# Separate storage for the key norm factors in the final pair of the projection and rotation phase

A Trainium2 kernel in raw Bass, reviewed for correctness before it was run.

## The reference

~~~python
import numpy as np
import jax
import jax.numpy as jnp
def _softmax(x, axis=-1):
    return jax.nn.softmax(x, axis=axis)
def _gelu(x):
    return jax.nn.gelu(x, approximate=True)
def _silu(x):
    return jax.nn.silu(x)
def _sigmoid(x):
    return jax.nn.sigmoid(x)
def _layernorm(x, axis=-1, eps=1e-05):
    m = jnp.mean(x, axis=axis, keepdims=True)
    v = jnp.var(x, axis=axis, keepdims=True)
    return (x - m) / jnp.sqrt(v + eps)
def _scatter_add(tgt, idx, src, axis=0):
    return tgt.at[idx].add(src)
def _segment_sum(src, seg, n):
    return jax.ops.segment_sum(src, seg, n)
kernel_name = 'mk_cond_resid_d4_seqx_r4_e2dbf8'
def setup_inputs(seed: int=0):
    np.random.seed(seed)
    _w = jnp.asarray
    def _rec_inputs():
        import jax
        import jax.numpy as jnp
        _rk = jax.random.key(seed)
        x = -7.109e-05 + 0.9999 * jax.random.normal(jax.random.fold_in(_rk, 1), (64, 64, 512), jnp.float32)
        _lenS = 64 - jax.random.randint(jax.random.fold_in(_rk, 7), (64,), 0, max(1, 64 // 4) + 1, jnp.int32)
        _lenS2 = 64 - jax.random.randint(jax.random.fold_in(_rk, 8), (64,), 0, max(1, 64 // 4) + 1, jnp.int32)
        itok_B_1_198 = jax.random.randint(jax.random.fold_in(_rk, 11), (64,), 1, 199, jnp.int32)
        itok_Bx257_0_4111 = jax.random.randint(jax.random.fold_in(_rk, 12), (64, 257), 0, 1028, jnp.int32)
        itok_B_37_3939 = jax.random.randint(jax.random.fold_in(_rk, 13), (64,), 37, 985, jnp.int32)
        itok_B_0_15 = jax.random.randint(jax.random.fold_in(_rk, 14), (64,), 0, 16, jnp.int32)
        itok_B_0_6 = jax.random.randint(jax.random.fold_in(_rk, 15), (64,), 0, 7, jnp.int32)
        return (x, itok_B_1_198, itok_Bx257_0_4111, itok_B_37_3939, itok_B_0_15, itok_B_0_6)
    x, itok_B_1_198, itok_Bx257_0_4111, itok_B_37_3939, itok_B_0_15, itok_B_0_6 = _rec_inputs()
    def _L0_cond_setup():
        import jax, jax.numpy as jnp
        import numpy as np
        B, C, T = (128, 64, 512)
        S, D = (200, 64)
        key = jax.random.key(seed)
        k1, k2, k3 = jax.random.split(key, 3)
        x = jax.random.normal(k1, (B, C, T), dtype=jnp.float32)
        conditions = jax.random.randint(k2, (B,), 0, S, dtype=jnp.int64)
        weights = jax.random.normal(k3, (S, C, D), dtype=jnp.float32) / jnp.sqrt(jnp.float32(C))
        return {'x': x, 'conditions': conditions, 'weights': weights}
    _L0_cond_all = _L0_cond_setup()
    _L0_cond_in = {k: v for k, v in _L0_cond_all.items() if k in ('weights',)}
    del _L0_cond_all
    def _L1_cond_setup():
        import jax, jax.numpy as jnp
        import numpy as np
        H, G, HD = (8, 4, 64)
        GSZ = H // G
        BLOCK = 16
        WINDOW = 256
        SCALE = 256.0 ** (-0.5)
        EPS = 1e-06
        THETA = 10000.0
        B, T, D = (16, 4, 512)
        NBLK = 257
        def _rms(x, scale):
            var = jnp.mean(x * x, axis=-1, keepdims=True)
            return x * jax.lax.rsqrt(var + EPS) * (1.0 + scale)
        def _rope(x, pos):
            half = HD // 2
            inv = 1.0 / THETA ** (jnp.arange(half, dtype=jnp.float32) / half)
            ang = pos[:, :, None].astype(jnp.float32) * inv
            cos = jnp.cos(ang)[:, None, :, :]
            sin = jnp.sin(ang)[:, None, :, :]
            x1, x2 = (x[..., :half], x[..., half:])
            return jnp.concatenate([x1 * cos - x2 * sin, x2 * cos + x1 * sin], axis=-1)
        key = jax.random.key(seed)
        ks = jax.random.split(key, 10)
        inv_d = 1.0 / np.sqrt(D)
        return {'x': jax.random.normal(ks[0], (B, T, D), jnp.float32), 'Wq': jax.random.normal(ks[1], (H * HD, D), jnp.float32) * inv_d, 'Wk': jax.random.normal(ks[2], (G * HD, D), jnp.float32) * inv_d, 'Wv': jax.random.normal(ks[3], (G * HD, D), jnp.float32) * inv_d, 'Wo': jax.random.normal(ks[4], (D, H * HD), jnp.float32) * inv_d, 'q_norm_scale': jax.random.normal(ks[5], (HD,), jnp.float32) * 0.02, 'k_norm_scale': jax.random.normal(ks[6], (HD,), jnp.float32) * 0.02, 'k_blocks': jax.random.normal(ks[7], (B * NBLK, G, BLOCK, HD), jnp.float32), 'v_blocks': jax.random.normal(ks[8], (B * NBLK, G, BLOCK, HD), jnp.float32), 'block_tables': jnp.arange(B * NBLK, dtype=jnp.int32).reshape(B, NBLK), 'kv_lens': jax.random.randint(ks[9], (B,), 0, 1024, dtype=jnp.int32)}
    _L1_cond_all = _L1_cond_setup()
    _L1_cond_in = {k: v for k, v in _L1_cond_all.items() if k in ('Wq', 'Wk', 'Wv', 'Wo', 'q_norm_scale', 'k_norm_scale', 'k_blocks', 'v_blocks')}
    del _L1_cond_all
    def _L2_cond_setup():
        import jax, jax.numpy as jnp
        import numpy as np
        key = jax.random.key(seed)
        k1, k2, k3, k4 = jax.random.split(key, 4)
        B, S, IN, OUT, E = (64, 64, 512, 512, 16)
        bound = 1.0 / np.sqrt(IN)
        x = jax.random.normal(k1, (B, S, IN), dtype=jnp.float32)
        idx = jax.random.randint(k2, (B,), 0, E, dtype=jnp.int64)
        W = jax.random.uniform(k3, (E, IN, OUT), dtype=jnp.float32, minval=-bound, maxval=bound)
        b = jnp.full((E, OUT), 0.1, dtype=jnp.float32)
        return {'x': x, 'id': idx, 'W': W, 'b': b}
    _L2_cond_all = _L2_cond_setup()
    _L2_cond_in = {k: v for k, v in _L2_cond_all.items() if k in ('W', 'b')}
    del _L2_cond_all
    def _L3_cond_setup():
        import jax, jax.numpy as jnp
        import numpy as np
        B, T, D_IN, D_OUT = (16, 512, 512, 512)
        N_ADAPTERS, RANK = (8, 16)
        key = jax.random.key(seed)
        k_x, k_w, k_a, k_b, k_s, k_idx = jax.random.split(key, 6)
        x = jax.random.normal(k_x, (B, T, D_IN), dtype=jnp.float32)
        W = jax.random.normal(k_w, (D_OUT, D_IN), dtype=jnp.float32) * (1.0 / np.sqrt(D_IN))
        A = jax.random.normal(k_a, (N_ADAPTERS, RANK, D_IN), dtype=jnp.float32) * 0.02
        Bm = jax.random.normal(k_b, (N_ADAPTERS, D_OUT, RANK), dtype=jnp.float32) * 0.02
        scalings = jnp.ones((N_ADAPTERS,), dtype=jnp.float32)
        adapter_idx = jax.random.randint(k_idx, (B,), 0, N_ADAPTERS, dtype=jnp.int32)
        return {'x': x, 'W': W, 'A': A, 'Bm': Bm, 'scalings': scalings, 'adapter_idx': adapter_idx}
    _L3_cond_all = _L3_cond_setup()
    _L3_cond_in = {k: v for k, v in _L3_cond_all.items() if k in ('W', 'A', 'Bm', 'scalings')}
    del _L3_cond_all
    return {'x': x, 'itok_B_1_198': itok_B_1_198, 'itok_Bx257_0_4111': itok_Bx257_0_4111, 'itok_B_37_3939': itok_B_37_3939, 'itok_B_0_15': itok_B_0_15, 'itok_B_0_6': itok_B_0_6, 'L0_cond_weights': _L0_cond_in['weights'], 'L1_cond_Wq': _L1_cond_in['Wq'], 'L1_cond_Wk': _L1_cond_in['Wk'], 'L1_cond_Wv': _L1_cond_in['Wv'], 'L1_cond_Wo': _L1_cond_in['Wo'], 'L1_cond_q_norm_scale': _L1_cond_in['q_norm_scale'], 'L1_cond_k_norm_scale': _L1_cond_in['k_norm_scale'], 'L1_cond_k_blocks': _L1_cond_in['k_blocks'], 'L1_cond_v_blocks': _L1_cond_in['v_blocks'], 'L2_cond_W': _L2_cond_in['W'], 'L2_cond_b': _L2_cond_in['b'], 'L3_cond_W': _L3_cond_in['W'], 'L3_cond_A': _L3_cond_in['A'], 'L3_cond_Bm': _L3_cond_in['Bm'], 'L3_cond_scalings': _L3_cond_in['scalings']}
def reference(x, itok_B_1_198, itok_Bx257_0_4111, itok_B_37_3939, itok_B_0_15, itok_B_0_6, L0_cond_weights, L1_cond_Wq, L1_cond_Wk, L1_cond_Wv, L1_cond_Wo, L1_cond_q_norm_scale, L1_cond_k_norm_scale, L1_cond_k_blocks, L1_cond_v_blocks, L2_cond_W, L2_cond_b, L3_cond_W, L3_cond_A, L3_cond_Bm, L3_cond_scalings):
    import jax
    import jax.numpy as jnp
    def _L0_cond_ref(x, conditions, weights):
        import jax, jax.numpy as jnp
        import numpy as np
        B, C, T = (128, 64, 512)
        S, D = (200, 64)
        w = weights[conditions]
        return jnp.einsum('bct,bcd->bdt', x, w)
    def _L1_cond_ref(x, Wq, Wk, Wv, Wo, q_norm_scale, k_norm_scale, k_blocks, v_blocks, block_tables, kv_lens):
        import jax, jax.numpy as jnp
        import numpy as np
        H, G, HD = (8, 4, 64)
        GSZ = H // G
        BLOCK = 16
        WINDOW = 256
        SCALE = 256.0 ** (-0.5)
        EPS = 1e-06
        THETA = 10000.0
        B, T, D = (16, 4, 512)
        NBLK = 257
        def _rms(x, scale):
            var = jnp.mean(x * x, axis=-1, keepdims=True)
            return x * jax.lax.rsqrt(var + EPS) * (1.0 + scale)
        def _rope(x, pos):
            half = HD // 2
            inv = 1.0 / THETA ** (jnp.arange(half, dtype=jnp.float32) / half)
            ang = pos[:, :, None].astype(jnp.float32) * inv
            cos = jnp.cos(ang)[:, None, :, :]
            sin = jnp.sin(ang)[:, None, :, :]
            x1, x2 = (x[..., :half], x[..., half:])
            return jnp.concatenate([x1 * cos - x2 * sin, x2 * cos + x1 * sin], axis=-1)
        Bx, Tx, _ = x.shape
        q = jnp.einsum('btd,od->bto', x, Wq).reshape(Bx, Tx, H, HD).transpose(0, 2, 1, 3)
        k = jnp.einsum('btd,od->bto', x, Wk).reshape(Bx, Tx, G, HD).transpose(0, 2, 1, 3)
        v = jnp.einsum('btd,od->bto', x, Wv).reshape(Bx, Tx, G, HD).transpose(0, 2, 1, 3)
        q = _rms(q, q_norm_scale)
        k = _rms(k, k_norm_scale)
        pos = kv_lens[:, None] + jnp.arange(Tx, dtype=jnp.int32)
        q = _rope(q, pos)
        k = _rope(k, pos)
        slot = pos // BLOCK
        off = pos % BLOCK
        blk = jnp.take_along_axis(block_tables, slot, axis=1)
        k_blocks = k_blocks.at[blk, :, off, :].set(k.transpose(0, 2, 1, 3))
        v_blocks = v_blocks.at[blk, :, off, :].set(v.transpose(0, 2, 1, 3))
        k_all = k_blocks[block_tables].transpose(0, 2, 1, 3, 4).reshape(Bx, G, -1, HD)
        v_all = v_blocks[block_tables].transpose(0, 2, 1, 3, 4).reshape(Bx, G, -1, HD)
        S = k_all.shape[2]
        qg = q.reshape(Bx, G, GSZ, Tx, HD)
        scores = jnp.einsum('bghtd,bgsd->bghts', qg, k_all) * SCALE
        kpos = jnp.arange(S, dtype=jnp.int32)
        allowed = (kpos[None, None, :] <= pos[:, :, None]) & (kpos[None, None, :] > pos[:, :, None] - WINDOW)
        scores = jnp.where(allowed[:, None, None, :, :], scores, -jnp.inf)
        p = jax.nn.softmax(scores, axis=-1)
        o = jnp.einsum('bghts,bgsd->bghtd', p, v_all).reshape(Bx, H, Tx, HD)
        o = o.transpose(0, 2, 1, 3).reshape(Bx, Tx, H * HD)
        return jnp.einsum('bto,do->btd', o, Wo)
    def _L2_cond_ref(x, id, W, b):
        import jax, jax.numpy as jnp
        import numpy as np
        Wg = W[id]
        bg = b[id]
        out = jnp.einsum('bsi,bio->bso', x, Wg) + bg[:, None, :]
        return out
    def _L3_cond_ref(x, W, A, Bm, scalings, adapter_idx):
        import jax, jax.numpy as jnp
        import numpy as np
        B, T, D_IN, D_OUT = (16, 512, 512, 512)
        N_ADAPTERS, RANK = (8, 16)
        H = jnp.einsum('btd,od->bto', x, W)
        A_b = A[adapter_idx]
        B_b = Bm[adapter_idx]
        s_b = scalings[adapter_idx]
        xa = jnp.einsum('btd,brd->btr', x, A_b)
        delta = jnp.einsum('btr,bor->bto', xa, B_b)
        delta = jax.lax.stop_gradient(delta * s_b[:, None, None])
        return H + delta
    x = x + _L0_cond_ref(x, itok_B_1_198, L0_cond_weights)
    x = x + _L1_cond_ref(x, L1_cond_Wq, L1_cond_Wk, L1_cond_Wv, L1_cond_Wo, L1_cond_q_norm_scale, L1_cond_k_norm_scale, L1_cond_k_blocks, L1_cond_v_blocks, itok_Bx257_0_4111, itok_B_37_3939)
    x = x + _L2_cond_ref(x, itok_B_0_15, L2_cond_W, L2_cond_b)
    x = x + _L3_cond_ref(x, L3_cond_W, L3_cond_A, L3_cond_Bm, L3_cond_scalings, itok_B_0_6)
    return x
_drawn_inputs = setup_inputs
def setup_inputs(seed=0):
    import zlib
    import numpy as np
    out = dict(_drawn_inputs(seed))
    spreads = {'L2_cond_b': (0.10000000149011612, 0.6), 'L3_cond_scalings': (1.0, 0.6)}
    factors = {'L1_cond_Wk': 13.451,
     'L1_cond_q_norm_scale': 8.0,
     'L1_cond_k_norm_scale': 64.0,
     'L1_cond_k_blocks': 2.838,
     'L1_cond_Wv': 2.685}
    for name, (base, spread) in spreads.items():
        noise = np.random.default_rng([zlib.crc32(name.encode()), seed]).standard_normal(out[name].shape)
        drawn = base * np.exp(spread * noise) if base else spread * noise
        out[name] = jnp.asarray(drawn.astype(out[name].dtype))
    for name, factor in factors.items():
        out[name] = (out[name] * factor).astype(out[name].dtype)
    return out
~~~

## The kernel before

This version failed with a data race:

~~~text
RaceCondition: Single-core race (core 0)
WRITE(ri) without proper synchronization with prior op READ(ri) which is Pool instruction #157, but this WRITE is only synchronized with Pool instructions through #153.
Prior Instruction I-1707 :  PL TensorTensor wait:S[kv_out]>=480 out=[dt.float32@KVR_set:[[512, 128], [1, 256]]] in=[dt.float32@RT_set+512:[[768, 128], [1, 256]], dt.float32@ri_set+8:[[12, 128], [1, 4], [0, 64]]] op=AluOpType.mult  update:S[keys_rotated]++1
Current Instruction I-953 : DVE Reciprocal wait:S[deviation_ready]>=32 out=[dt.float32@ri_set+8:[[12, 128], [1, 4]]] in=[dt.float32@sd_set+8:[[12, 128], [1, 4]]]  update:S[norm_ready]++1
~~~

Parts that the change does not touch are left out, as marked.

~~~python
from contextlib import ExitStack
import concourse.bass as bass
from concourse import mybir
F32 = mybir.dt.float32
I32 = mybir.dt.int32
F32R = mybir.dt.float32r
BF16 = mybir.dt.bfloat16
ALU = mybir.AluOpType
ACT = mybir.ActivationFunctionType
AXX = mybir.AxisListType.X
NB, T, D = 64, 64, 512
PAIRS = NB // 2
P = 128
KC = D // P
H, G, HD = 8, 4, 64
GP = G // 2
BLOCK, NBLK, NPOOL = 16, 257, 4112
WINDOW = 256
SCALE = 256.0 ** -0.5
EPS = 1e-6
SLOTS = 21
SPAN = SLOTS * BLOCK
CH = SPAN // 3
NCH = 3
WSLOTS = 5
NW = NB * WSLOTS
SLOT_MAX = NBLK - SLOTS
RUNS, WRUNS = NBLK - SLOTS + 1, NBLK - WSLOTS + 1
MSPLIT = 512 // (2 * BLOCK)
A_MAX = (NBLK * BLOCK - T) - BLOCK * SLOT_MAX
MASKW = SPAN + A_MAX
BIG = float(1 << 17)
NEG = -1e30
KVW = 2 * G * HD
E, NA, RANK, S0 = 16, 8, 16, 200
BD_CLEARED = 3
IDENT_MADE = 5
N_CONST = 19
SPLACE = NB * SLOTS // 3
SPER = SLOTS // 3
SHIFTW = CH + (SPER - 1) * BLOCK
EARLY = 8
PI = 3.141592653589793
C1, C2 = 6.28125, 0.0019353071795864769
MAGIC = 12582912.0
# ... lines 46 to 60 left out
def exact_products(mm, out, pairs, start, stop):
    todo = [(l, r) for lh, ll, rh, rl in pairs for l, r in ((lh, rh), (lh, rl), (ll, rh))]
    for i, (l, r) in enumerate(todo):
        last = mm(out, l, r, start=start and i == 0, stop=stop and i == len(todo) - 1)
    return last
def build(nc, t, out):
    ctx = ExitStack()
    with ctx:
        def sb(name, shape, dt=F32):
            return ctx.enter_context(nc.sbuf_tensor(name, shape, dt))
        def sem(name):
            return ctx.enter_context(nc.semaphore(name))
        bank = [ctx.enter_context(nc.psum_tensor(f"bank{i}", [P, 512], F32)) for i in range(8)]
        x1_d = nc.dram_tensor("x1_scratch", [PAIRS, P, D], F32).ap()
        qt_d = nc.dram_tensor("qt_scratch", [PAIRS, P, D], F32).ap()
        kv_d = nc.dram_tensor("kv_scratch", [NB * T, KVW], F32).ap()
        tab_d = nc.dram_tensor("tab_scratch", [NB, SLOTS], F32).ap()
        tabw_d = nc.dram_tensor("tabw_scratch", [NB, WSLOTS], F32).ap()
        x_v = t["x"].rearrange("(n p) f -> n p f", p=P)
        kvd_v = kv_d.rearrange("(n p) f -> n p f", p=P)
        out_v = out.rearrange("(n p) f -> n p f", p=P)
        w0_v = t["w0"].rearrange("(s c) d -> s c d", c=T)
        w2_v = t["w2"].rearrange("(e p) f -> e p f", p=P)
        b2_v = t["b2"].unsqueeze(1).to_broadcast([E, T, D])
        ident = sb("ident", [P, P])
        mask = sb("mask", [P, MASKW])
        pm = sb("pm", [P, 1], I32)
        pmf = sb("pmf", [P, 1])
        idxT = sb("idxT", [CH, 2 * NCH, NB], I32)
        moff = sb("moff", [1, NB], I32)
        eid = sb("eid", [1, NB], I32)
        adapt = sb("adapt", [P, NB])
        KVE = sb("KVE", [CH, 2 * NCH * KVW])
        idxs_e = sb("idxs_e", [CH, 2, 2 * NCH], I32)
        QT = sb("QT", [P, 2, KC, T])
        NWL = KC * D * 2 + KC * P + D
        wlh = sb("wlh", [P, NWL], F32R)
        wll = sb("wll", [P, NWL], F32R)
        def late(tile, which):
            a, n = {"wo": (0, D), "w3": (KC * D, D), "a": (2 * KC * D, P), "b": (2 * KC * D + KC * P, D)}[which]
            k = 1 if which == "b" else KC
            return tile[:, a:a + k * n].rearrange("p (k n) -> p k n", k=k)
        s_const = sem("const_ready")
        s_small = sem("small_in")
        s_tabg = sem("page_numbers_in")
        s_posin = sem("positions_in")
        s_pass_pool = sem("pool_passed")
        s_pass_dve = sem("dve_passed")
        s_prep = sem("prep_step")
        s_wqkv = [sem(f"wqkv_in{k}") for k in range(KC)]
        s_wlate = sem("late_weights_in")
        s_tabout = sem("tables_out")
        s_tabin = sem("tables_back")
        s_cnt = sem("counts_ready")
        s_lw = sem("writers_ready")
        s_placed = sem("writers_placed")
        s_idx = sem("indices_ready")
        s_arg = sem("angles_ready")
        s_sin = sem("sines_ready")
        s_cond = sem("cond_in")
        s_ve = sem("values_out_of_psum")
        s_wqh = sem("wqkv_high")
        s_wq = sem("wqkv_split")
        s_wlh = sem("late_high")
        s_wl = sem("late_split")
        s_xth = sem("x1t_high")
        s_sum = sem("rotation_summed")
        s_rsum = sem("rotation_half")
        s_ri = sem("norm_ready")
        s_xin = sem("x_in")
        s_bd = sem("w0_block_ready")
        s_l0 = sem("l0_done")
        s_x1 = sem("x1_ready")
        s_xtp = sem("x1_turned")
        s_xt = sem("x1t_ready")
        s_qps = sem("q_done")
        s_kvps = sem("kv_done")
        s_qe = sem("q_copied")
        s_kve = sem("kv_copied")
        s_var = sem("variance_ready")
        s_sd = sem("deviation_ready")
        s_rope = sem("rope_step")
        s_qr = sem("rotated_ready")
        s_kr = sem("keys_rotated")
        s_qtp = sem("q_turned")
        s_qt = sem("qt_ready")
        s_x1o = sem("x1_out")
        s_qto = sem("qt_out")
        s_kvo = sem("kv_out")
        s_reg_e = [sem(f"gather_args{i}") for i in range(2)]
        s_old_e = [sem(f"kv_old{i}") for i in range(2)]
        s_new_e = [sem(f"kv_new{i}") for i in range(2)]
        pa = ExitStack()
        with pa:
            def sa(name, shape, dt=F32):
                return pa.enter_context(nc.sbuf_tensor(name, shape, dt))
            wlr = sa("wlr", [P, NWL])
            wqkv = wlr[:, 0:KC * 1024].rearrange("p (k n) -> p k n", k=KC)
            wqh = sa("wqh", [P, KC, 1024], F32R)
            wql = sa("wql", [P, KC, 1024], F32R)
            bd = sa("bd", [P, P])
            X = sa("X", [P, D])
            X1 = sa("X1", [P, D])
            XTH = sa("XTH", [P, KC, P], F32R)
            XTL = sa("XTL", [P, KC, P], F32R)
            QK = sa("QK", [P, H + G, HD])
            SQ = sa("SQ", [P, H + G, HD])
            RT = sa("RT", [P, H + G, HD])
            SW = sa("SW", [P, H + G, HD])
            KVR = sa("KVR", [P, KVW])
            QR = sa("QR", [P, H, HD])
            ss = sa("ss", [P, H + G])
            var = sa("var", [P, H + G])
            sd = sa("sd", [P, H + G])
            ri = sa("ri", [P, H + G])
            tab1 = sa("tab1", [P, 2, PAIRS, HD])
            tab2 = sa("tab2", [P, 2, PAIRS, HD])
            inv = sa("inv", [P, HD // 2])
            nsc = sa("nsc", [P, 2, HD])
            nscn = sa("nscn", [P, 2, HD])
            kvb = sa("kvb", [P, PAIRS], I32)
            cond = sa("cond", [1, NB], I32)
            pos = sa("pos", [P, PAIRS])
            trig = sa("trig", [P, 5, PAIRS, HD // 2])
            ang, tr, trk = trig[:, 0], trig[:, 1:3], trig[:, 3:5]
            kvi = sa("kvi", [NB, 1], I32)
            kvf = sa("kvf", [NB, 1])
            ti = sa("ti", [NB, 1], I32)
            si = sa("si", [NB, 1], I32)
            slot0 = sa("slot0", [NB, 1])
            slotw = sa("slotw", [NB, 1])
            rw = sa("rw", [NB, 1])
            kri = sa("kri", [1, NB], I32)
            krf = sa("krf", [1, NB])
            kr2 = sa("kr2", [1, NB], I32)
            kr3 = sa("kr3", [1, NB])
            i257 = sa("i257", [NB, NW], I32)
            f257 = sa("f257", [NB, NW])
            i80i = sa("i80i", [NB, WSLOTS * BLOCK], I32)
            u80 = sa("u80", [NB, WSLOTS * BLOCK])
            v80 = sa("v80", [NB, WSLOTS * BLOCK])
            c80 = sa("c80", [NB, WSLOTS, 2, BLOCK])
            uc = sa("uc", [NB, WSLOTS, 2, 2 * BLOCK], BF16)
            parts = sa("parts", [NB, NB * SLOTS], BF16)
            shiftf = sa("shiftf", [NB, SHIFTW])
            shift = sa("shift", [NB, SHIFTW], BF16)
            bco = sa("bco", [NB, 1], I32)
            bcf = sa("bcf", [NB, 1])
            mxi = sa("mxi", [NB, WSLOTS], I32)
            mxf = sa("mxf", [NB, WSLOTS])
            row21 = sa("row21", [NB, 1], I32)
            row5 = sa("row5", [NB, 1], I32)
            tabi21 = sa("tabi21", [NB, SLOTS], I32)
            tabi5 = sa("tabi5", [NB, WSLOTS], I32)
            v80b = sa("v80b", [NB, WSLOTS * BLOCK], BF16)
            later = sa("later", [NB, WSLOTS, NW], BF16)
            shared = KVE[0:NB, 0:(WSLOTS - 1) * NB * SLOTS // 2].bitcast(BF16)
            mr_last = sa("mr_last", [NB, NB * SLOTS], BF16)
            mr = [shared[:, i * NB * SLOTS:(i + 1) * NB * SLOTS] for i in range(WSLOTS - 1)] + [mr_last[:, :]]
            tab21 = sa("tab21", [NB, SLOTS])
            tab5 = sa("tab5", [NB, WSLOTS])
            flat = trig[0:NB, :, :, :].rearrange("p a b c -> p (a b c)")
            phys = flat[:, 0:SPAN].rearrange("p (m u) -> p m u", u=BLOCK)
            none, some = (trig[0:CH, 3 + i, :, :].rearrange("p b c -> p (b c)")[:, 0:NCH * NB] for i in range(2))
            ew, twb = wlr[0:NB, 0:NW], wlr[0:NB, NW:2 * NW]
            trb = wlr[0:NB, 2 * NW:2 * NW + NB * SLOTS].rearrange("p (b s) -> p b s", s=SLOTS)
            adi = sa("adi", [P, NB], I32)
            adf = sa("adf", [P, NB])
            pni = sa("pni", [P, 1], I32)
            pns = sa("pns", [P, 1], I32)
            pnf = sa("pnf", [P, 1])
            scal = sa("scal", [P, 1])
            N_SMALL = 6
            block = pa.enter_context(nc.Block())
            def bodies(eng, body, between={}):
                cuts = sorted({1, PAIRS - 3, PAIRS - 2, PAIRS - 1, PAIRS} | set(between))
                begin = 0
                for cut in cuts:
                    if cut + 1 - begin <= 2:
                        for p in range(begin, cut + 1):
                            body(p)
                    else:
                        with eng.Fori(begin, cut + 1) as p:
                            body(p)
                    begin = cut + 1
                    if cut in between:
                        between[cut]()
            def has_pair(q):
                return not isinstance(q, int) or 0 <= q < PAIRS
            def in_turn(*parts):
                def run():
                    for part in parts:
                        part()
                return run
            RTL, SWL = (X1[:, i * G * HD:(i + 1) * G * HD].rearrange("p (g d) -> p g d", g=G) for i in range(2))
            def is_last(p):
                return isinstance(p, int) and p == PAIRS - 1
            PREP = {}
            @block.vector
            def _(dve):
                n = [0]
                def step(ins, name=None):
                    n[0] += 1
                    ins.then_inc(s_prep, 1)
                    if name:
                        PREP[name] = n[0]
                    dve.wait_ge(s_prep, n[0])
                v = nc.vector
                dve.wait_ge(s_const, 2)
                step(v.tensor_copy(pmf[:, :], pm[:, :]))
                def both(ins_of):
                    for k, turn in (0, 0.0), (1, 0.25):
                        n[0] += 1
                        ins_of(k, turn).then_inc(s_prep, 1)
                    dve.wait_ge(s_prep, n[0])
                def angles(a, b):
                    w = b - a
                    x, y, z = ang[:, a:b], tr[:, :, a:b], trk[:, :, a:b]
                    step(v.tensor_tensor(x, pos[:, a:b].unsqueeze(2).to_broadcast([P, w, HD // 2]),
                                         inv[:, :].unsqueeze(1).to_broadcast([P, w, HD // 2]), ALU.mult))
                    yield
                    both(lambda k, turn: v.tensor_scalar(z[:, k], x, 1.0 / (2 * PI), turn, ALU.mult, ALU.add))
                    yield
                    both(lambda k, turn: v.tensor_scalar(z[:, k], z[:, k], MAGIC, MAGIC, ALU.add, ALU.subtract))
                    yield
                    both(lambda k, turn: v.scalar_tensor_tensor(y[:, k], z[:, k], -C1, x, ALU.mult, ALU.add))
                    yield
                    both(lambda k, turn: v.scalar_tensor_tensor(y[:, k], z[:, k], -C2, y[:, k], ALU.mult, ALU.add))
                    yield
                    both(lambda k, turn: v.tensor_scalar(y[:, k], y[:, k], turn * 2 * PI, 3.1415925, ALU.add, ALU.min))
                    yield
# ... lines 292 to 296 left out
                def tables(a, b):
                    hh = HD // 2
                    for q in range(2):
                        def w(tile, c):
                            return tile[:, q, c:c + hh].unsqueeze(1).to_broadcast([P, b - a, hh])
                        v.tensor_tensor(tab1[:, q, a:b, 0:hh], trk[:, 1, a:b], w(nsc, 0), ALU.mult)
                        v.tensor_tensor(tab1[:, q, a:b, hh:HD], trk[:, 1, a:b], w(nsc, hh), ALU.mult)
                        v.tensor_tensor(tab2[:, q, a:b, 0:hh], trk[:, 0, a:b], w(nsc, 0), ALU.mult)
                        step(v.tensor_tensor(tab2[:, q, a:b, hh:HD], trk[:, 0, a:b], w(nscn, hh), ALU.mult))
                def indices():
# ... lines 307 to 320 left out
                    yield
                    step(v.scalar_tensor_tensor(rw[:, :], slotw[:, :], -float(BLOCK), kvf[:, :], ALU.mult, ALU.add))
                    yield
                    step(v.scalar_tensor_tensor(krf[:, :], kr3[:, :], float(BLOCK), krf[:, :], ALU.mult, ALU.subtract))
                    yield
                    step(v.tensor_scalar(moff[:, :], krf[:, :], float(A_MAX), None, ALU.add))
                    yield
                    step(v.tensor_copy(f257[:, :], i257[:, :]))
                    step(v.tensor_copy(shift[:, :], shiftf[:, :]))
                    yield
                    step(v.scalar_tensor_tensor(row21[:, :], pmf[0:NB, 0:1], float(RUNS), slot0[:, :],
                                                ALU.mult, ALU.add))
                    yield
                    step(v.scalar_tensor_tensor(row5[:, :], pmf[0:NB, 0:1], float(WRUNS), slotw[:, :],
                                                ALU.mult, ALU.add), "rows")
                    yield
                    step(v.tensor_copy(u80[:, :], i80i[:, :]))
                    yield
                    step(v.tensor_scalar(u80[:, :], u80[:, :], rw[:, 0:1], None, ALU.subtract))
                    yield
                    step(v.tensor_scalar(v80[:, :], u80[:, :], 0.0, None, ALU.is_ge))
                    yield
                    step(v.scalar_tensor_tensor(v80[:, :], u80[:, :], float(T), v80[:, :], ALU.is_lt, ALU.mult))
                    yield
                    step(v.tensor_copy(mxf[:, :], mxi[:, :]))
                    yield
                    step(v.tensor_copy(v80b[:, :], v80[:, :]))
                    yield
                    by_slot = v80[:, :].rearrange("p (a b) -> p a b", a=WSLOTS)
                    step(v.tensor_scalar(c80[:, :, 0, :], by_slot, pmf[0:NB, 0:1], None, ALU.mult))
                    yield
                    step(v.scalar_tensor_tensor(c80[:, :, 1, :], u80[:, :].rearrange("p (a b) -> p a b", a=WSLOTS),
                                                1.0, by_slot, ALU.add, ALU.mult))
                    yield
                    dve.wait_ge(s_tabg, 32)
                    step(v.tensor_copy(tab21[:, :], tabi21[:, :]))
                    step(v.tensor_copy(tab5[:, :], tabi5[:, :]), "tables")
                    yield
                    dve.wait_ge(s_tabin, 32)
                    for i in range(WSLOTS):
                        step(v.tensor_scalar(ew[:, :], twb[:, :], tab5[:, i:i + 1], None, ALU.is_equal))
                        yield
                        step(v.scalar_tensor_tensor(later[:, i, :], f257[:, :], mxf[:, i:i + 1], ew[:, :],
                                                    ALU.is_lt, ALU.mult), "later")
                        yield
                    for i in range(WSLOTS):
                        step(v.tensor_scalar(mr[i],
                                             trb[:, :, :].rearrange("p b s -> p (b s)"),
                                             tab5[:, i:i + 1], None, ALU.is_equal), f"mr{i}")
                        yield
                    dve.wait_ge(s_cnt, 1)
                    beaten = bank[5][0:NB, 0:WSLOTS * BLOCK].rearrange("p (a b) -> p a b", a=WSLOTS)
                    for part in range(2):
                        step(v.scalar_tensor_tensor(uc[:, :, part, 0:BLOCK], beaten, 0.0, c80[:, :, part, :],
                                                    ALU.is_equal, ALU.mult), "uc")
                    yield
                    io = f257[:, 0:BLOCK].unsqueeze(1).to_broadcast([NB, SLOTS, BLOCK])
                    step(v.scalar_tensor_tensor(phys[:, :, :], tab21[:, :].unsqueeze(2).to_broadcast([NB, SLOTS, BLOCK]),
                                                float(BLOCK), io, ALU.mult, ALU.add))
                    yield
                    for n_ in range(3):
                        dve.wait_ge(s_lw, n_ + 1)
                        step(v.tensor_copy(parts[:, n_ * SPLACE:(n_ + 1) * SPLACE], bank[5 + n_][0:NB, 0:SPLACE]), "parts")
                    yield
                    dve.wait_ge(s_placed, 1)
                    lw, old = (bank[k][0:CH, 0:NCH * NB] for k in (5, 6))
                    step(v.tensor_scalar(none, lw, 0.0, BIG, ALU.is_equal, ALU.mult))
                    step(v.tensor_scalar(some, lw, 0.0, BIG, ALU.is_gt, ALU.mult))
                    yield
                    step(v.scalar_tensor_tensor(idxT[:, NCH:2 * NCH, :].rearrange("p c b -> p (c b)"), lw, -1.0, none,
                                                ALU.add, ALU.add))
                    v.tensor_tensor(idxT[:, 0:NCH, :].rearrange("p c b -> p (c b)"), old, some, ALU.add
                                    ).then_inc(s_idx, 1)
                    yield
                    step(v.tensor_scalar(pns[:, :], pni[:, :], 4, None, ALU.arith_shift_right))
                    yield
                    step(v.tensor_copy(pnf[:, :], pns[:, :]))
                    yield
                    step(v.tensor_copy(adf[:, :], adi[:, :]))
                    yield
                    step(v.tensor_scalar(adapt[:, :], adf[:, :], pnf[:, 0:1], scal[:, 0:1], ALU.is_equal, ALU.mult))
                    yield
                def first(q):
                    dve.wait_ge(s_xin, at(q, 16, 15))
                    dve.wait_ge(s_l0, at(q, 1, 0))
                    wait(dve, s_x1o, 16 * q)
                    wait(dve, s_xtp, q)
                    v.tensor_tensor(X1[:, :], bank[0][:, :], X[:, :], ALU.add).then_inc(s_x1, 1)
                def turned(q):
                    dve.wait_ge(s_xth, at(q, 1, 0))
                    v.tensor_tensor(XTL[:, :, :].rearrange("p a b -> p (a b)"), bank[1][:, :],
                                    XTH[:, :, :].rearrange("p a b -> p (a b)").bitcast(F32),
                                    ALU.subtract).then_inc(s_xt, 1)
                R = 5
                def rotated(p, a, b, q, which):
                    dst, tab = ((RT, tab1), (SW, tab2))[which - 1]
                    v.tensor_tensor(dst[:, a:b, :], QK[:, a:b, :],
                                    tab[:, q, bass.ds(p, 1), :].to_broadcast([P, b - a, HD]),
                                    ALU.mult).then_inc(s_rope, 1)
                def variance(a, b):
                    v.tensor_scalar(var[:, a:b], ss[:, a:b], 1.0 / HD, EPS, ALU.mult, ALU.add).then_inc(s_var, 1)
                def keys_then_queries(p):
                    hh, done = HD // 2, R * p
                    dve.wait_ge(s_kve, p + 1)
                    dve.wait_ge(s_x1o, 16 * PAIRS)
                    dve.wait_ge(s_xtp, PAIRS)
                    for dst, tab in (RTL, tab1), (SWL, tab2):
                        v.tensor_tensor(dst, QK[:, H:H + G, :], tab[:, 1, p:p + 1, :].to_broadcast([P, G, HD]),
                                        ALU.mult).then_inc(s_rope, 1)
                    v.tensor_reduce(ss[:, H:H + G], SQ[:, H:H + G, :], AXX, ALU.add).then_inc(s_rope, 1)
                    dve.wait_ge(s_rope, done + 3)
                    variance(H, H + G)
                    v.tensor_tensor(RTL[:, :, 0:hh], RTL[:, :, 0:hh], SWL[:, :, hh:HD], ALU.add).then_inc(s_rope, 1)
                    v.tensor_tensor(RTL[:, :, hh:HD], RTL[:, :, hh:HD], SWL[:, :, 0:hh], ALU.add).then_inc(s_rope, 1)
                    dve.wait_ge(s_sd, p + 1)
                    v.reciprocal(ri[:, H:H + G], sd[:, H:H + G]).then_inc(s_ri, 1)
                    dve.wait_ge(s_rope, done + 5)
                    dve.wait_ge(s_ri, p + 1)
                    v.tensor_tensor(X[:, 0:G * HD].rearrange("p (g d) -> p g d", g=G), RTL,
                                    ri[:, H:H + G].unsqueeze(2).to_broadcast([P, G, HD]), ALU.mult).then_inc(s_kr, 1)
                    dve.wait_ge(s_qe, p + 1)
                    v.tensor_reduce(ss[:, 0:H], SQ[:, 0:H, :], AXX, ALU.add).then_inc(s_rope, 1)
                    dve.wait_ge(s_rope, done + 6)
                    variance(0, H)
                    dve.wait_ge(s_sum, p)
                    dve.wait_ge(s_qr, p)
                    rotated(p, 0, H, 0, 1)
                    rotated(p, 0, H, 0, 2)
                    dve.wait_ge(s_rope, done + 8)
                    v.tensor_tensor(RT[:, 0:H, 0:hh], RT[:, 0:H, 0:hh], SW[:, 0:H, hh:HD], ALU.add
                                    ).then_inc(s_rope, 1)
                    v.tensor_tensor(RT[:, 0:H, hh:HD], RT[:, 0:H, hh:HD], SW[:, 0:H, 0:hh], ALU.add
                                    ).then_inc(s_rope, 1)
                    dve.wait_ge(s_sd, p + 2)
                    v.reciprocal(ri[:, 0:H], sd[:, 0:H]).then_inc(s_ri, 1)
                    dve.wait_ge(s_rope, done + 10)
                    dve.wait_ge(s_ri, p + 2)
                    dve.wait_ge(s_qtp, p)
                    v.tensor_tensor(QR[:, :, :], RT[:, 0:H, :], ri[:, 0:H].unsqueeze(2).to_broadcast([P, H, HD]),
                                    ALU.mult).then_inc(s_qr, 1)
                def body(p):
                    if is_last(p):
                        return keys_then_queries(p)
                    if has_pair(p):
                        dve.wait_ge(s_qe, at(p, 1, 0))
                        wait(dve, s_sum, p)
                        rotated(p, 0, H, 0, 2)
                        wait(dve, s_qr, p)
                        rotated(p, 0, H, 0, 1)
                    if has_pair(p + 1) and not (isinstance(p, int) and p == 0):
                        turned(p + 1)
                    if not has_pair(p):
                        return
                    dve.wait_ge(s_kve, at(p, 1, 0))
                    rotated(p, H, H + G, 1, 1)
                    rotated(p, H, H + G, 1, 2)
                    v.tensor_reduce(ss[:, :], SQ[:, :, :], AXX, ALU.add).then_inc(s_rope, 1)
                    dve.wait_ge(s_rope, at(p, R, R - 1))
                    v.tensor_scalar(var[:, :], ss[:, :], 1.0 / HD, EPS, ALU.mult, ALU.add).then_inc(s_var, 1)
                    if has_pair(p + 2):
                        first(p + 2)
                    dve.wait_ge(s_sd, at(p, 1, 0))
                    v.reciprocal(ri[:, :], sd[:, :]).then_inc(s_ri, 1)
                def split(high, low, raw):
                    return v.tensor_tensor(low, raw, high.bitcast(F32), ALU.subtract)
                def weight_low(k):
                    dve.wait_ge(s_wqh, k + 1)
                    split(wqh[:, k, :], wql[:, k, :], wqkv[:, k, :]).then_inc(s_wq, 1)
                weight_low(0)
                weight_low(1)
                first(0)
                weight_low(2)
                weight_low(3)
                turned(0)
                dve.wait_ge(s_posin, 16 * 3)
                step(v.tensor_scalar(pos[:, :], kvb[:, :], pmf[:, 0:1], None, ALU.add))
                for _ in angles(0, EARLY):
                    pass
                first(1)
                turned(1)
                dve.wait_ge(s_small, 16 * N_SMALL)
                step(v.tensor_scalar(nsc[:, :, :], nsc[:, :, :], 1.0, None, ALU.add))
                step(v.tensor_scalar(nscn[:, :, :], nsc[:, :, :], -1.0, None, ALU.mult))
                dve.wait_ge(s_sin, 1)
                tables(0, EARLY // 2)
                work = indices()
                def go_on(n_steps, of=None):
                    def run():
                        for _ in range(n_steps):
                            next(of or work)
                    return run
                def more_tables(a, b):
                    def run():
                        dve.wait_ge(s_sin, 2)
                        tables(a, b)
                    return run
                def late_low(i):
                    def run():
                        dve.wait_ge(s_wlh, i + 1)
                        part = slice(i * 1024, (i + 1) * 1024)
                        split(wlh[:, part], wll[:, part], wlr[:, part]).then_inc(s_wl, 1)
                    return run
                between = {p: go_on(1, rest) for p in (0, 1, 2, 4)}
                between.update({3: lambda: tables(EARLY // 2, EARLY), 5: go_on(2, rest),
                                6: in_turn(go_on(1, rest), go_on(5))})
                between.update({7: more_tables(EARLY, 12), 9: more_tables(12, 16), 12: more_tables(16, 20),
                                13: more_tables(20, 24), 14: more_tables(24, 28), 22: more_tables(28, PAIRS)})
                between.update({8: go_on(11), 10: go_on(8), 11: go_on(1)})
                between.update({15: go_on(4), 16: go_on(4), 17: go_on(3), 18: go_on(2), 19: go_on(2), 20: go_on(2)})
                between.update({21: go_on(1), 23: go_on(2), 26: go_on(4)})
                between.update({27: late_low(0), 28: late_low(1), 29: late_low(2),
                                31: in_turn(late_low(3), late_low(4))})
                bodies(dve, body, between)
                assert next(work, "end") == "end"
            @block.sync
            def _(sp):
                sp.dma_start(cond[:, :], t["cond"].rearrange("(o b) -> o b", o=1)).then_inc(s_cond, 16)
                sp.dma_start(X[:, :], x_v[0]).then_inc(s_xin, 16)
                def blocks(q):
                    numbers = [sp.value_load(cond[0:1, bass.ds(q * 2 + half, 1)], min_val=0, max_val=S0 - 1)
                               for half in range(2)]
                    wait(sp, s_l0, q)
                    for half, number in enumerate(numbers):
                        part = slice(half * T, (half + 1) * T)
                        sp.dma_start(bd[part, part], w0_v[bass.ds(number, 1)]).then_inc(s_bd, 16)
                sp.wait_ge(s_cond, 16)
                sp.wait_ge(s_const, BD_CLEARED)
                blocks(0)
                sp.dma_start(kvb[0:T, :], t["kv2"][0, :].partition_broadcast(T)).then_inc(s_posin, 16)
                sp.dma_start(kvb[T:P, :], t["kv2"][1, :].partition_broadcast(T)).then_inc(s_posin, 16)
                sp.dma_start(inv[:, :], t["inv"].partition_broadcast(P)).then_inc(s_posin, 16)
                for dst, src in (
                    (nsc[:, 0, :], t["qs"].partition_broadcast(P)),
                    (nsc[:, 1, :], t["ks"].partition_broadcast(P)),
                    (kvi[:, :], t["kv"].rearrange("(b o) -> b o", o=1)),
# ... lines 556 to 569 left out
                def body(p):
# ... lines 571 to 579 left out
                    if has_pair(p - 1):
                        sp.wait_ge(s_kr, at(p - 1, 1, 0))
                        sp.wait_ge(s_ve, at(p - 1, 1, 0))
                        rows = X if is_last(p - 1) else KVR
# ... lines 584 to 614 left out
            def _(pool):
# ... lines 616 to 648 left out
                def body(p):
# ... lines 650 to 657 left out
                    pool.wait_ge(s_sum, at(p, 1, 0))
                    pool.wait_ge(s_ri, at(p, 1, 0))
                    wait(pool, s_kvo, 16 * p)
                    g.tensor_tensor(KVR[:, 0:G * HD].rearrange("p (g d) -> p g d", g=G), RT[:, H:H + G, :],
                                    ri[:, H:H + G].unsqueeze(2).to_broadcast([P, G, HD]),
                                    ALU.mult).then_inc(s_kr, 1)
                    wait(pool, s_qtp, p)
                    g.tensor_tensor(QR[:, :, :], RT[:, 0:H, :], ri[:, 0:H].unsqueeze(2).to_broadcast([P, H, HD]),
                                    ALU.mult).then_inc(s_qr, 1)
                def pages():
# ... lines 668 to 697 left out
            def _(act):
# ... lines 699 to 722 left out
                def keys_then_queries(p):
# ... lines 724 to 730 left out
                    act.wait_ge(s_var, p + 1)
                    nc.scalar.activation(sd[:, H:H + G], var[:, H:H + G], ACT.Sqrt).then_inc(s_sd, 1)
                    act.wait_ge(s_qps, p + 1)
                    copy(QK[:, 0:H, :], bq)
# ... lines 735 to 739 left out
                    act.wait_ge(s_var, p + 2)
                    nc.scalar.activation(sd[:, 0:H], var[:, 0:H], ACT.Sqrt).then_inc(s_sd, 1)
                def body(p):
                    if is_last(p):
# ... lines 744 to 759 left out
                    if has_pair(p):
                        act.wait_ge(s_var, at(p, 1, 0))
                        nc.scalar.activation(sd[:, :], var[:, :], ACT.Sqrt).then_inc(s_sd, 1)
                        wait(act, s_kvo, 16 * p)
                        copy(KVR[:, G * HD:KVW], bank[3][:, G * HD:KVW]).then_inc(s_ve, 1)
# ... lines 765 to 855 left out
        with pb:
            def sbt(name, shape, dt=F32):
                return pb.enter_context(nc.sbuf_tensor(name, shape, dt))
            KV = [KVE[:, i * NCH * KVW:(i + 1) * NCH * KVW].rearrange("p (c f) -> p c f", c=NCH) for i in range(2)]
            KV += [sbt(f"KV{i}", [CH, NCH, KVW]) for i in range(2, 4)]
            idxs = [idxs_e[:, i, :] for i in range(2)] + [sbt(f"idxs{i}", [CH, 2 * NCH], I32) for i in range(2, 4)]
            FM = [sbt(f"FM{i}", [P, SPAN]) for i in range(4)]
            QB = [sbt(f"QB{i}", [P, 2, KC, T]) for i in range(2)]
            KT = [sbt(f"KT{i}", [P, GP, SPAN]) for i in range(2)]
            SM = [sbt(f"SM{i}", [P, SPAN]) for i in range(2)]
            PR = [sbt(f"PR{i}", [P, SPAN]) for i in range(2)]
            PT = [sbt(f"PT{i}", [CH, NCH, P]) for i in range(2)]
            OTH = sbt("OTH", [P, KC, 2, T], F32R)
            OTL = sbt("OTL", [P, KC, 2, T], F32R)
# ... lines 870 to 877 left out
            BB = sbt("BB", [P, D])
            XBB = sbt("XBB", [P, D])
            XO = sbt("XO", [P, D])
# ... lines 881 to 883 left out
            XAM = sbt("XAM", [P, 2, T])
            XAH = sbt("XAH", [P, P], F32R)
            XAL = sbt("XAL", [P, P], F32R)
# ... lines 887 to 1091 left out
            def _(dve):
# ... lines 1093 to 1103 left out
                def norm(p, j):
                    dve.wait_ge(s_e, at(p, 8, 2 * j + 1))
                    v.reciprocal(rinv[:, 2 * j:2 * j + 2], rs[:, 2 * j:2 * j + 2]).then_inc(s_rinv, 1)
                    dve.wait_ge(s_rinv, at(p, 4, j))
                    for g2 in range(2):
# ... lines 1109 to 1117 left out
                def body(pr, attention, dense, adapted):
# ... lines 1119 to 1130 left out
                    if adapted:
                        dve.wait_ge(s_xa, at(r, 1, 0))
                        v.tensor_tensor(XAM[:, :, :], bank[7][:, 0:P].rearrange("p (b t) -> p b t", b=2),
                                        adapt[:, bass.ds(r * 2, 2)].unsqueeze(2).to_broadcast([P, 2, T]),
                                        ALU.mult).then_inc(s_xam, 1)
                        xam = XAM[:, :, :].rearrange("p b t -> p (b t)")
# ... lines 1137 to 1316 left out
def kernel(**inputs):
# ... lines 1318 to 1354 left out
    t = {k: nc.dram_tensor(f"in_{k}", v.shape, mybir.dt.from_np(v.dtype), kind="ExternalInput").ap()
         for k, v in arrays.items()}
    out = nc.dram_tensor("out_dram", (NB * T, D), F32, kind="ExternalOutput").ap()
# ... lines 1358 to 1361 left out
~~~

## The change

In the last pair the Vector engine normalises and rotates the keys itself, while the Pool engine may still be scaling the keys of the pair before it. The change gives that trip its own reciprocal tile, `riL`, so the Vector engine no longer overwrites `ri[:, H:H+G]` while Pool reads it. The query half keeps using `ri[:, 0:H]`, behind its existing wait on `s_qr`. This removes the reported race and leaves the early start of the last keys intact.

~~~diff
--- before.py
+++ after.py
@@ -172,8 +172,9 @@
             ss = sa("ss", [P, H + G])
             var = sa("var", [P, H + G])
             sd = sa("sd", [P, H + G])
             ri = sa("ri", [P, H + G])
+            riL = sa("riL", [P, G])
             tab1 = sa("tab1", [P, 2, PAIRS, HD])
             tab2 = sa("tab2", [P, 2, PAIRS, HD])
             inv = sa("inv", [P, HD // 2])
             nsc = sa("nsc", [P, 2, HD])
@@ -432,13 +433,13 @@
                     variance(H, H + G)
                     v.tensor_tensor(RTL[:, :, 0:hh], RTL[:, :, 0:hh], SWL[:, :, hh:HD], ALU.add).then_inc(s_rope, 1)
                     v.tensor_tensor(RTL[:, :, hh:HD], RTL[:, :, hh:HD], SWL[:, :, 0:hh], ALU.add).then_inc(s_rope, 1)
                     dve.wait_ge(s_sd, p + 1)
-                    v.reciprocal(ri[:, H:H + G], sd[:, H:H + G]).then_inc(s_ri, 1)
+                    v.reciprocal(riL[:, :], sd[:, H:H + G]).then_inc(s_ri, 1)
                     dve.wait_ge(s_rope, done + 5)
                     dve.wait_ge(s_ri, p + 1)
                     v.tensor_tensor(X[:, 0:G * HD].rearrange("p (g d) -> p g d", g=G), RTL,
-                                    ri[:, H:H + G].unsqueeze(2).to_broadcast([P, G, HD]), ALU.mult).then_inc(s_kr, 1)
+                                    riL[:, :].unsqueeze(2).to_broadcast([P, G, HD]), ALU.mult).then_inc(s_kr, 1)
                     dve.wait_ge(s_qe, p + 1)
                     v.tensor_reduce(ss[:, 0:H], SQ[:, 0:H, :], AXX, ALU.add).then_inc(s_rope, 1)
                     dve.wait_ge(s_rope, done + 6)
                     variance(0, H)
~~~

## The check

The check is the build for the chip, then a run in the instruction-level simulator with its race detector on. The run must end, and the outputs must be finite and agree with the reference within bounds. The ways it can end:

A. it passes
B. a data race: two accesses to the same memory (SBUF, PSUM or DRAM) that nothing orders, a PSUM bank conflict among them
C. a semaphore race: a wait that different increments can meet, or an increment or clear that is not ordered with a wait and can change what the wait sees
D. deadlock or hang: instructions wait on each other for ever, whether the build finds the cycle, the simulator stops, or the run times out
E. NaN or inf turns up in an output or on the way
F. wrong values: finite, but they differ from the reference by more than the check allows
G. a read of memory that was never written or still holds another tile's data, or an access out of bounds
H. the build refuses the kernel: no space, an operand or instruction that the hardware rules do not allow, or a check of the builder such as low-precision accumulation
I. the chip stops the program with an error

## The review, before the run

The changed code runs once, at p = 31, on the Vector engine.

**`riL`.** The only writer is `v.reciprocal(riL[:, :], sd[:, H:H + G])`. The only reader is the multiply after `dve.wait_ge(s_ri, p + 1)`. Thirty-one reciprocals precede it, so this one brings `s_ri` to 32, which is what the wait asks. Both shapes are [128, 4], and all four columns are written before the read. The reported pair on `ri[:, H:H+G]` is gone.

**`ri[:, 0:H]`.** The later reciprocal still overwrites what Pool reads for pair 30. `dve.wait_ge(s_qr, p)` asks for 31, and Pool's 31st increment sits on that read. Safe.

**`sd`, `var`, `ss`.** ACT writes `sd[:, H:H+G]` and then raises `s_sd` to 32, which DVE waits for. The query half uses other columns and counts 33. Safe.

**`s_rope`.** `done` = 155. Two products and one reduce reach 158, two adds 160, the query reduce 161, two products 163, two adds 165. The waits at +3, +5, +6, +8 and +10 match.

**`X1` as `RTL`/`SWL`.** The waits `s_x1o` ≥ 512 and `s_xtp` ≥ 32 cover the DMA and the transposes. Safe.

**`X` as the output row.** `first(31)` had waited for `s_xin` and `s_l0`. Its own read of `X` precedes `s_x1`, and the `s_x1o` wait should follow from that. Safe.

**Space.** The visible phase-one tiles come to about 206 KiB per partition. The Trainium skill's page "SBUF — State Buffer" puts the usable part at about 208 KiB. Sixteen more bytes, or a padded 32, should fit.

**Numerics.** The arithmetic is the same reciprocal and product as before.

**`s_kr`: least trust.** This semaphore has two incrementing engines. Pool's `KVR` multiply increments it for pairs 0 to 30. The DVE multiply into `X` increments it for pair 31 with `.then_inc(s_kr, 1)`. SP waits on intermediate values: `sp.wait_ge(s_kr, at(p - 1, 1, 0))`, which is 31 for pair 30 and 32 for pair 31.

The earlier report shows that DVE, at its reciprocal, is ordered only after Pool instruction #153. Pool #157 is the `KVR` multiply of pair 30, as its wait `kv_out>=480` = 16·30 shows, and that instruction carries Pool's 31st increment.

Between the reciprocal and the DVE multiply stand only waits on `s_rope` and `s_ri`. In this trip both are met by DVE's own increments, so neither adds any order against Pool. `dve.wait_ge(s_sum, p)` and `dve.wait_ge(s_qr, p)` come after the multiply.

So 30 increments from Pool plus one from DVE can also make 31. SP's wait for pair 30 could then pass while Pool is still writing `KVR[:, 0:256]`. The accompanying `s_ve` wait covers only ACT's value half.

The separate tile removes the memory conflict and leaves this counter conflict in place. In the simulated timing Pool probably finishes first, so stored values may be right. A detector that judges by ordering should still object to an increment of `s_kr` that does not follow Pool's 31st.

`s_qr` has the same two incrementing engines, but DVE waits for 31 there before adding the 32nd. `s_kr` has no such wait. A `dve.wait_ge(s_kr, p)` before the key multiply, or a separate semaphore for the last keys, would close it.

**Other outcomes.** If DVE did overtake Pool in the simulation, the `KVR` DMA would show as a data race. No wait cycle was added: `s_kr` still totals 32, so a deadlock is unlikely.

Chances: A 0.24, B 0.10, C 0.59, D 0.02, E 0.01, F 0.02, G 0.01, H 0.01, I 0.00.

Forecast: C

## The result

The version failed with a semaphore race.

~~~text
SemaphoreRace: DVE (I-956) increments semaphore 144:keys_rotated from 31 to 32 and is not ordered after SP (I-1496)'s wait for it >= 31, which can be met by Pool (I-1707) (incremented it to 31) and also by this update: on hardware the wait may pass after either.
~~~

## The repair

A later version passed the same check. Against the failing version:

~~~diff
--- before.py
+++ after.py
@@ -136,18 +136,19 @@
         s_qps = sem("q_done")
         s_kvps = sem("kv_done")
         s_qe = sem("q_copied")
         s_kve = sem("kv_copied")
         s_var = sem("variance_ready")
         s_sd = sem("deviation_ready")
         s_rope = sem("rope_step")
         s_qr = sem("rotated_ready")
         s_kr = sem("keys_rotated")
+        s_krl = sem("last_keys_rotated")
         s_qtp = sem("q_turned")
         s_qt = sem("qt_ready")
         s_x1o = sem("x1_out")
         s_qto = sem("qt_out")
         s_kvo = sem("kv_out")
         s_reg_e = [sem(f"gather_args{i}") for i in range(2)]
         s_old_e = [sem(f"kv_old{i}") for i in range(2)]
         s_new_e = [sem(f"kv_new{i}") for i in range(2)]
         pa = ExitStack()
@@ -432,19 +433,19 @@
                     dve.wait_ge(s_rope, done + 3)
                     variance(H, H + G)
                     v.tensor_tensor(RTL[:, :, 0:hh], RTL[:, :, 0:hh], SWL[:, :, hh:HD], ALU.add).then_inc(s_rope, 1)
                     v.tensor_tensor(RTL[:, :, hh:HD], RTL[:, :, hh:HD], SWL[:, :, 0:hh], ALU.add).then_inc(s_rope, 1)
                     dve.wait_ge(s_sd, p + 1)
                     v.reciprocal(riL[:, :], sd[:, H:H + G]).then_inc(s_ri, 1)
                     dve.wait_ge(s_rope, done + 5)
                     dve.wait_ge(s_ri, p + 1)
                     v.tensor_tensor(X[:, 0:G * HD].rearrange("p (g d) -> p g d", g=G), RTL,
-                                    riL[:, :].unsqueeze(2).to_broadcast([P, G, HD]), ALU.mult).then_inc(s_kr, 1)
+                                    riL[:, :].unsqueeze(2).to_broadcast([P, G, HD]), ALU.mult).then_inc(s_krl, 1)
                     dve.wait_ge(s_qe, p + 1)
                     v.tensor_reduce(ss[:, 0:H], SQ[:, 0:H, :], AXX, ALU.add).then_inc(s_rope, 1)
                     dve.wait_ge(s_rope, done + 6)
                     variance(0, H)
                     dve.wait_ge(s_sum, p)
                     dve.wait_ge(s_qr, p)
                     rotated(p, 0, H, 0, 1)
                     rotated(p, 0, H, 0, 2)
                     dve.wait_ge(s_rope, done + 8)
@@ -573,19 +574,22 @@
                         blocks(p + 2)
                     if has_pair(p + 1):
                         sp.wait_ge(s_x1, at(p + 1, 1, 0))
                         sp.dma_start(x1_d[bass.ds(p + 1, 1)], X1[:, :]).then_inc(s_x1o, 16)
                     if has_pair(p + 2):
                         sp.dma_start(X[:, :], x_v[bass.ds(p + 2, 1)]).then_inc(s_xin, 16)
                     if has_pair(p - 2) and not is_last(p - 1):
                         store_qt(p - 2)
                     if has_pair(p - 1):
-                        sp.wait_ge(s_kr, at(p - 1, 1, 0))
+                        if is_last(p - 1):
+                            sp.wait_ge(s_krl, 1)
+                        else:
+                            sp.wait_ge(s_kr, at(p - 1, 1, 0))
                         sp.wait_ge(s_ve, at(p - 1, 1, 0))
                         rows = X if is_last(p - 1) else KVR
                         sp.dma_start(kvd_v[bass.ds(p - 1, 1)], rows[:, :]).then_inc(s_kvo, 16)
                     if is_last(p - 1):
                         store_qt(p - 2)
                 def tables_out():
                     sp.wait_ge(s_prep, PREP["tables"])
                     sp.dma_start(tab_d, tab21[:, :]).then_inc(s_tabout, 16)
                     sp.dma_start(tabw_d, tab5[:, :]).then_inc(s_tabout, 16)
~~~

## Which parts matter

Each of these was run through the same check:

- only the part of the repair at lines 145 to 145 (from `s_qtp = sem("q_turned")`) of the failing version: failed with a semaphore race, as before
- the repair without its part at lines 441 to 441 (from `riL[:, :].unsqueeze(2).to_broadcast([P, G, HD]), ALU.mult).then_inc(s_`) of the failing version: failed with a semaphore race, as before
- the repair without its part at lines 582 to 582 (from `sp.wait_ge(s_kr, at(p - 1, 1, 0))`) of the failing version: deadlocked ("DeadlockException: Deadlock detected! / simulate(): machine quiescent with 5 timeline(s) still parked — deadlock: /   core 0 I-1499: parked on SemWait { wait: SyncWait { sync_type: semaphore, id: 144, ant_name: Some("keys_rotated"), wait_mode: sem_ge_imm, wait_value: Some(32), wait_reg: None }, receive_overhead_ns: 0 }")

## Why

The fault is one counter raised by two engines with nothing ordering the engines at the point where it matters. Pool raises `s_kr` once per pair at its `KVR` multiply, for pairs 0 to 30. The Vector engine raises it for pair 31 at the key multiply into `X`, which ends in `.then_inc(s_kr, 1)`. SP reads the counter with `sp.wait_ge(s_kr, at(p - 1, 1, 0))`, which asks for 31 before it stores pair 30 from `KVR`.

Thirty-one can be reached in two ways: 31 increments from Pool, or 30 from Pool and one from DVE. The earlier report gives `wait:S[kv_out]>=480` for I-1707. Since 480 = 16·30, that is Pool's multiply for pair 30. The new message says that I-1707 raised the counter to 31 and DVE (I-956) raised it to 32. So in the simulated run the order was the intended one.

Nothing enforces that order. Before its key multiply DVE waits on `s_kve`, `s_x1o`, `s_xtp`, `s_sd` and its own `s_rope` and `s_ri`. None of these needs Pool's pair-30 multiply. The wait that would, `dve.wait_ge(s_qr, p)`, comes later in the code. The wait `dve.wait_ge(s_sum, p)` beside it would not: Pool's multiply for pair 30 itself waits for the same `s_sum` ≥ 31. Nor does DVE wait for anything that follows SP's wait. The detector therefore reports that DVE's update "is not ordered after" that wait.

The sharing of `s_kr` was already in the version before. There the data race on `ri` was reported first, at a reciprocal that stands ahead of this multiply in DVE's program. The tile `riL` removed that race and neither causes nor cures the second one.

The repair has three parts that work together:

- The declaration of `s_krl`. Alone it changes nothing: that run failed with the same class of race.
- The DVE multiply now raises `s_krl`. Without this part the run still ended in a semaphore race. This line removes the second source of `s_kr`.
- SP waits `sp.wait_ge(s_krl, 1)` for the last pair and keeps `s_kr` for the others. Without this part the run deadlocked. In code order, DVE's key multiply stands in its trip for pair 31 and raises only `s_krl`. SP's wait for that pair comes when `p - 1` is 31 and asks `s_kr` for 32. Pool raises `s_kr` 31 times, so no instruction is left to make the 32nd increment. The message shows this: `keys_rotated`, `wait_value: Some(32)`.

This is a cure and not a silencing. With the repair, `s_kr` has Pool as its only source, so 31 means that Pool's pair-30 multiply has finished. `s_krl` has one source, one increment and one wait.

The evidence does not settle how likely DVE is to overtake Pool on a chip. It also does not show whether a wait on `s_kr` in DVE before the multiply would satisfy the detector (not run). Such a wait would order DVE after Pool's increment, while the message speaks of order after SP's wait.

## On a chip

It could do harm: if DVE's key multiply finished before Pool's pair-30 multiply, SP could pass its wait at 31 and store `KVR` while its key half was old or half written, which would give wrong keys with no error. This rests on the code and on the tool's words "on hardware the wait may pass after either", and agrees with the Trainium skill's page "Trainium Architecture — The Big Picture", where engines run in parallel and are ordered only by semaphores. How often that timing would occur is not shown.

## The review in hindsight

The forecast was right. The deciding step was to list every engine that increments `s_kr` and then ask whether a smaller count from one plus a count from the other also makes a waited value: "30 increments from Pool plus one from DVE can also make 31." The earlier report's `kv_out>=480` tied the unordered Pool instruction to pair 30. The later place of `dve.wait_ge(s_qr, p)` closed the way out.

One point is left open. The review stated the rule as an increment "that does not follow Pool's 31st". The message words it otherwise: DVE's increment is not ordered after SP's wait. The first remedy offered, `dve.wait_ge(s_kr, p)` before the key multiply, was not run, so it is not shown whether the detector would accept it. The second, "a separate semaphore for the last keys", is the repair that passed.

The comparison with `s_qr` was also incomplete. DVE waits there for 31, but it also has `dve.wait_ge(s_qtp, p)` before its `s_qr` increment. If the turning of the queries itself waits on `s_qr`, as its place suggests in code left out above, that line puts DVE after the consumer's wait.

## What to carry to other kernels

When a special last trip moves work to another engine, list every semaphore that the moved instruction raises, not only the buffers it writes. For each wait on an intermediate value, check whether a different mix of increments can reach it, and whether the other engine's increment is ordered after that wait. A separate semaphore for the moved work cures this only if the increment and the wait move together: here the declaration alone and the move without the new increment still raced, and the move without the new wait deadlocked. A data race that is reported first can hide such a fault further on.
